# A change to a kernel

A Trainium2 kernel in raw Bass. Each change is traced through the code before it is run; then its result is given, and at the end why.

## The inputs

From the reference program:

~~~python
kernel_name = 'mk_early_fusion_d1_tok_img512_r4_da41ed'
~~~

The reference program's inputs, by name, type and shape:

~~~text
x: float32 [128, 3, 176, 208]
txt: float32 [128, 32, 128]
L0_tok_W: float32 [128, 768]
L0_tok_b: float32 [128]
L0_tok_cls_token: float32 [1, 1, 128]
L0_tok_pos_emb: float32 [1, 144, 1]
L0_attn_We1: float32 [128, 256]
L0_attn_be1: float32 [256]
L0_attn_We2: float32 [256, 128]
L0_attn_be2: float32 [128]
L0_attn_Wk1: float32 [128, 256]
L0_attn_bk1: float32 [256]
L0_attn_Wk2: float32 [256, 128]
L0_attn_bk2: float32 [128]
L0_ffn_Wr: float32 [128, 8]
L0_ffn_W1: float32 [8, 128, 512]
L0_ffn_b1: float32 [8, 512]
L0_ffn_W2: float32 [8, 512, 128]
L0_ffn_b2: float32 [8, 128]
~~~

## The kernel

This version passes the check below. Parts that the changes do not touch are left out, as marked.

~~~python
import concourse.bass as bass
from concourse import mybir
from contextlib import ExitStack
import numpy as np
IMGS = 128
PATCHES = 143
TXT = 32
TOK = 1 + PATCHES + TXT
HALF = TOK // 2
D = 128
PK = 6
PAIRS = IMGS // 2
IMG_ROWS1 = 1 + PATCHES - HALF
HID = 256
DA = 64
E = 8
F = 512
FT = F // 128
CAP = 1024
CH = CAP // 128
COLS = 2 * IMGS
BLK = COLS // 128
EPS = 1e-5
GRP = 128 // E
GN = HALF * COLS // GRP
LATE = 32
SPLIT = HALF * (COLS - LATE) // GRP
HI_BITS = 14
LO_BITS = 16
HI_STEPS = HI_BITS // 2
STEPS = (HI_BITS + LO_BITS) // 2
BIG = 1 << 16
RANKED = (0, 1, 3, 4, 5, 6, 7, 2)
LOOK = 4
RING = 3
TW = HALF + 2
def fusion_program(nc, x, txt, tok_w, tok_b, cls, pos, w_up, b_up, w_e2, b_e2, w_kq, b_kq,
                   wr, w1, b1, w2, b2, ident, upto, after, before, group, rank, number, out):
    f32, bf16, i32, u16 = mybir.dt.float32, mybir.dt.bfloat16, mybir.dt.int32, mybir.dt.uint16
    f32r = mybir.dt.float32r
    ALU = mybir.AluOpType
    ACT = mybir.ActivationFunctionType
    AX = mybir.AxisListType
    pair_rows = out.rearrange("(t m) (c p) d -> t p (m c) d", m=2, c=2)
    rows_dram = out.rearrange("i n d -> (i n) d")
    xm_dram = nc.dram_tensor("xm_dram", (IMGS * TOK, D), mybir.dt.float32, kind="Internal").ap()
    xm_pairs = xm_dram.rearrange("(t c p) d -> t p c d", c=4, p=HALF)
    lg_dram = [nc.dram_tensor(name, (E, HALF * n), mybir.dt.float32, kind="Internal").ap()
               for name, n in (("lg_early", COLS - LATE), ("lg_late", LATE))]
    ctx = ExitStack()
    with ctx:
        def sb(name, shape, dt=f32):
            return ctx.enter_context(nc.sbuf_tensor(name, shape, dt))
        def sem(name):
            return ctx.enter_context(nc.semaphore(name))
        ident_s = sb("ident_s", [128, 128])
        upto_s = sb("upto_s", [HALF, HALF])
        after_s = sb("after_s", [HALF, HALF])
        before_s = sb("before_s", [128, 128])
        group_s = sb("group_s", [128, 128])
        rank_u = sb("rank_u", [128, CAP], u16)
        number_s = sb("number_s", [128, CH + BLK])
        upto_b = sb("upto_b", [HALF, HALF], bf16)
        after_b = sb("after_b", [HALF, HALF], bf16)
        ones_b = sb("ones_b", [HALF, HALF], bf16)
        ones_s = sb("ones_s", [128, 128])
        eps_s = sb("eps_s", [128, 8])
        half_s = sb("half_s", [128, 8])
        tokw_s = sb("tokw_s", [128, PK, D])
        tokb_s = sb("tokb_s", [D, 1])
        cls_s = sb("cls_s", [D, 1])
        pos_s = sb("pos_s", [HALF, 2])
        wup_s = sb("wup_s", [D, 4, 128])
        bup_s = sb("bup_s", [128, 4])
        we2_s = sb("we2_s", [128, 2, D])
        be2_s = sb("be2_s", [128, D])
        wkq_s = sb("wkq_s", [128, 2, 128])
        bkq_s = sb("bkq_s", [128, 1])
        wr_s = sb("wr_s", [D, E])
        sizes = (PK * D, PK * D, PK * 2 * PATCHES, PK * 2 * PATCHES, 4 * TOK, 4 * TOK)
        parts = sb("parts", [128, sum(sizes)], f32r)
        ends = np.cumsum((0,) + sizes)
        part = [parts[:, a:b] for a, b in zip(ends[:-1].tolist(), ends[1:].tolist())]
        tokw_hi, tokw_lo = [p.rearrange("p (k d) -> p k d", k=PK) for p in part[0:2]]
        wup_hi = sb("wup_hi", [D, 4, 128], f32r)
        wup_lo = sb("wup_lo", [D, 4, 128], f32r)
        wkq_hi = sb("wkq_hi", [128, 2, 128], f32r)
        wkq_lo = sb("wkq_lo", [128, 2, 128], f32r)
        w1_s = sb("w1_s", [D, E, F])
        b1_s = sb("b1_s", [128, E, FT])
        w2_s = sb("w2_s", [128, E, FT, D])
        b2_s = sb("b2_s", [128, E, D])
        xs = sb("xs", [128, 2, PK, 2 * PATCHES])
        xs_hi, xs_lo = [p.rearrange("p (k n) -> p k n", k=PK) for p in part[2:4]]
        shared = sb("shared", [128, 2 * FT * 512])
        hid = shared[:, 0:8 * TOK].rearrange("p (m n) -> p m n", m=4)
        hT = shared[:, 8 * TOK:12 * TOK].rearrange("p (k m n) -> p k m n", k=2, m=2)
        h0 = shared[0:HALF, 12 * TOK:12 * TOK + 8 * D].rearrange("p (k m c d) -> p k m c d", k=2, m=2, c=2)
        prob = shared[0:HALF, 12 * TOK + 8 * D:16 * TOK + 8 * D].rearrange("p (c k) -> p c k", c=4)
        st1 = sb("st1", [HALF, 4, 6])
        mv1 = sb("mv1", [HALF, 4, 2])
        rs1 = sb("rs1", [HALF, 2, 4])
        xn = sb("xn", [HALF, 4, D])
        xnT_hi = sb("xnT_hi", [D, 2 * TOK], f32r)
        xnT_lo = sb("xnT_lo", [D, 2 * TOK], f32r)
        hid_hi, hid_lo = [p.rearrange("p (m n) -> p m n", m=2) for p in part[4:6]]
        kT = sb("kT", [DA, 2 * TOK])
        qT = sb("qT", [DA, 2 * TOK])
        emb = sb("emb", [HALF, 4, D])
        nmax = sb("nmax", [HALF, 4])
        rsum = sb("rsum", [HALF, 4])
        rinv = sb("rinv", [HALF, 4])
        probT = sb("probT", [HALF, 2, 2, TOK])
        h1 = sb("h1", [HALF, 2, 4, D])
        st2 = sb("st2", [HALF, 4, 6])
        mv2 = sb("mv2", [HALF, 4, 2])
        rs2 = sb("rs2", [HALF, 2, 4])
        xm = sb("xm", [HALF, 2, 4, D])
        xmT = sb("xmT", [D, 2 * TOK])
        lg_y = sb("lg_y", [128, E * COLS])
        lg = lg_y[0:HALF, :].rearrange("p (e c) -> p e c", e=E)
        prb = sb("prb", [HALF, E, COLS])
        numbers = sb("numbers", [128, 2 * GN])
        lgs = numbers[:, 0:GN]
        prs = numbers[:, GN:2 * GN]
        hi = sb("hi", [128, GN], u16)
        lo = sb("lo", [128, GN], u16)
        above = sb("above", [128, GN], u16)
        reach = sb("reach", [128, 3, GN], bf16)
        pmax = sb("pmax", [HALF, E])
        spread = sb("spread", [128, 128])
        ngmax = sb("ngmax", [128, E])
        ngown = sb("ngown", [128, 1])
        sum_p = sb("sum_p", [HALF, E])
        pinv = sb("pinv", [128, E])
        thr = sb("thr", [128, 2])
        thr_i = sb("thr_i", [128, 2], i32)
        thr_b = sb("thr_b", [128, 1], i32)
        limit = sb("limit", [HALF, E])
        cand = sb("cand", [128, 3])
        base = sb("base", [128, 3])
        lift = sb("lift", [128, 3])
        bit = sb("bit", [128, 1])
        low = sb("low", [128, 3])
        met = sb("met", [128, 3])
        gain = sb("gain", [128, 1])
        cnt = sb("cnt", [128, 3])
        rows_s = sb("rows_s", [128, 1])
        ngroup_s = sb("ngroup_s", [128, 128])
        cntg = sb("cntg", [HALF, E])
        scan = shared[0:HALF, 0:E * COLS].rearrange("p (e c) -> p e c", e=E)
        gteq = shared[0:HALF, E * COLS:2 * E * COLS].bitcast(bf16).rearrange("p (w e c) -> p w e c", w=2, e=E)
        gt, eq = gteq[:, 0], gteq[:, 1]
        need = sb("need", [HALF, E])
        zero_s = sb("zero_s", [HALF, COLS])
        tie = sb("tie", [HALF, E, COLS], bf16)
        sel = sb("sel", [HALF, E, COLS + 1], bf16)
        dsel = sb("dsel", [HALF, E, COLS], bf16)
        table = sb("table", [128, E, BLK, TW], bf16)
        tot = sb("tot", [128, BLK, E])
        first = sb("first", [128, BLK, E])
        begun = sb("begun", [128, 2, BLK, CAP], bf16)
        passed = sb("passed", [128, CH, HALF], bf16)
        slot = sb("slot", [128, 2, CH])
        place = sb("place", [128, 2, CH])
        row = sb("row", [128, E, CH], i32)
        g = xs[:].rearrange("p s k n -> p (s k n)")[:, 0:RING * CH * D].rearrange("p (e c d) -> p e c d", e=RING, c=CH)
        gT = numbers[:, 0:2 * CH * 128].rearrange("p (k c n) -> p k c n", k=2, c=CH)
        CT = CH * 128
        gT_hi, gT_lo = [parts[:, k * 2 * CT:(k + 1) * 2 * CT].rearrange("p (k c n) -> p k c n", k=2, c=CH)
                        for k in range(2)]
        w1_hi, w1_lo = [parts[:, 4 * CT + k * 2 * F:4 * CT + (k + 1) * 2 * F].rearrange("p (k f) -> p k f", k=2)
                        for k in range(2)]
        vexp = sb("vexp", [128, E, CH])
        val = sb("val", [128, E, CH])
        act1 = shared[:, :].rearrange("p (k f n) -> p k f n", k=2, f=FT)
        y = lg_y[:, :].rearrange("p (k c d) -> p k c d", k=4, c=4)
        B = [ctx.enter_context(nc.psum_tensor(f"bank{n}", [128, 512], f32)) for n in range(8)]
        s_w = sem("weights_loaded")
        s_w2 = sem("late_weights_loaded")
        s_const = sem("constants_made")
        s_wt = sem("patch_weights_loaded")
        s_wh = sem("weights_rounded")
        s_wl = sem("weights_split")
        s_ht0 = sem("class_column_set")
        s_x = [sem("x_loaded_0"), sem("x_loaded_1")]
        s_txt = [sem("txt_loaded_0"), sem("txt_loaded_1")]
        s_xh = sem("x_halves_rounded")
        s_xl = sem("x_halves_split")
        s_pj = [sem("proj_half_done"), sem("proj_done")]
        s_hT = sem("hT_ready")
        s_t0 = sem("h_turned")
        s_h0 = sem("h0_ready")
        s_st1 = sem("stats1_ready")
        s_mv1 = sem("meanvar1_ready")
        s_r1 = [sem("variance1_plus_eps"), sem("rstd1_ready")]
        s_xn = sem("xn_ready")
        s_t1 = sem("xn_turned")
        s_xnT = sem("xnT_rounded")
        s_xnl = sem("xnT_split")
        s_up = sem("up_done")
        s_ra = sem("relu_by_act")
        s_rh = sem("hid_rounded")
        s_rl = [sem("hid_0_split"), sem("hid_1_split")]
        s_kq = sem("kq_done")
        s_k = sem("kT_ready")
        s_q = sem("qT_ready")
        s_em = sem("emb_done")
        s_emb = sem("emb_ready")
        s_sc = sem("scores_done")
        s_nm = sem("nmax_ready")
        s_exp = sem("exp_done")
        s_ta = sem("prob_turned")
        s_pa = sem("probT_by_act")
        s_pd = sem("probT_by_dve")
        s_ri = sem("rinv_ready")
        s_o = sem("attention_done")
        s_h1 = sem("h1_ready")
        s_st2 = sem("stats2_ready")
        s_mv2 = sem("meanvar2_ready")
        s_r2 = [sem("variance2_plus_eps"), sem("rstd2_ready")]
        s_xm = sem("xm_ready")
        s_t2 = sem("xm_turned")
        s_xmT = sem("xmT_ready")
        s_l = sem("logits_done")
        s_lg = sem("logits_kept")
        s_out = [sem("rows_stored_0"), sem("rows_stored_1")]
        s_xs = [sem("xm_stored_0"), sem("xm_stored_1")]
        b_ls = sem("logits_in_scratch")
        b_ll = sem("logits_by_group")
        b_pm = sem("group_max_ready")
        b_sp = sem("spread_ready")
        b_sT = sem("spread_turned")
        b_ng = sem("ngmax_ready")
        b_no = sem("ngown_ready")
        b_ps = sem("prs_ready")
# ... lines 237 to 281 left out
        NW = 11
        NL = 10
        def slot16(t, par):
            return 8 * (t - par) + 16
        def wait(eng, s, value):
            if not isinstance(value, int) or value > 0:
                eng.wait_ge(s, value)
        def steps(eng, step):
            for t in range(-2, 2):
                step(t, t % 2)
            with eng.Fori(2, PAIRS - 5, 2) as i:
                step(i, 0)
                step(i + 1, 1)
            for t in range(PAIRS - 4, PAIRS + 2):
                step(t, t % 2)
        def there(t):
            return not isinstance(t, int) or 0 <= t < PAIRS
        def product(pe, to, w_hi, w_lo, x_hi, x_lo, start, stop):
            pe.matmul(to, w_lo, x_hi, start=start, stop=False)
            pe.matmul(to, w_hi, x_hi, start=False, stop=False)
            return pe.matmul(to, w_hi, x_lo, start=False, stop=stop)
        def looked_up(e):
            return B[6:8] if e < LOOK else B[0:2]
        UP = [B[2], B[3], B[4], B[6]]
# ... lines 306 to 308 left out
            def load_x(t, par):
                wait(sp, s_xl, 2 * t - 2)
                sp.dma_start(xs[:, par], x[t]).then_inc(s_x[par], 16)
# ... lines 312 to 318 left out
            def load_txt(t, par):
                wait(sp, s_h1, t - 1)
                sp.dma_start(h0[IMG_ROWS1:HALF, par, :, 1, :], txt[t]).then_inc(s_txt[par], 16)
            def store(t, par):
                wait(sp, s_h1, t + 1)
                sp.dma_start(pair_rows[t], h1[:, par]).then_inc(s_out[par], 16)
# ... lines 325 to 330 left out
            def store_xm(t, par):
                wait(sp, s_xm, t + 1)
                sp.dma_start(xm_pairs[t], xm[:, par]).then_inc(s_xs[par], 16)
            def step(t, par):
                if there(t + 3):
                    load_x(t + 3, 1 - par)
                if there(t - 1):
                    store_xm(t - 1, 1 - par)
                store(t, par)
                if there(t + 2):
                    load_txt(t + 2, par)
# ... lines 342 to 347 left out
            def to_scratch(part, cols):
                sp.dma_start(lg_dram[part].rearrange("e (p c) -> p e c", p=HALF), lg[:, :, cols]).then_inc(b_ls, 16)
            def by_group(part, cols):
                sp.wait_ge(b_ls, 16 * (part + 1))
                sp.dma_start(lgs[:, cols], lg_dram[part].rearrange("e (k n) -> (e k) n", k=GRP)).then_inc(b_ll, 16)
# ... lines 353 to 364 left out
        def _(pe):
            pe.wait_ge(s_wl, 1)
            def project(t, par, half):
                pe.wait_ge(s_xl, 2 * t + 1 + half)
                if half == 0:
                    wait(pe, s_hT, t - 1)
                    wait(pe, s_lg, t - 4)
                for k in range(3 * half, 3 * half + 3):
                    last = product(pe, B[par][:, 0:2 * PATCHES], tokw_hi[:, k, :], tokw_lo[:, k, :],
                                   xs_hi[:, k, :], xs_lo[:, k, :], k == 0, k == PK - 1)
                last.then_inc(s_pj[half], 1)
            def turn_h(t, par):
                pe.wait_ge(s_hT, t + 1)
                wait(pe, s_h1, t - 1)
                if isinstance(t, int) and t == 0:
                    pe.wait_ge(s_w, 16 * NW)
                    pe.wait_ge(s_wl, 2)
# ... lines 382 to 388 left out
            def turn_rows(bank, src, done):
                for c in range(4):
                    last = pe.transpose(bank[:, c * HALF:(c + 1) * HALF], src[:, c, :],
                                        ident_s[0:HALF, 0:HALF])
                last.then_inc(done, 1)
            def up(t):
                pe.wait_ge(s_xnl, t + 1)
                for m in range(4):
                    if m == 0:
                        wait(pe, s_pa, t)
                    if m == 1:
                        wait(pe, s_pd, t)
                    product(pe, UP[m][:, 0:2 * TOK], wup_hi[:, m, :], wup_lo[:, m, :], xnT_hi[:],
                            xnT_lo[:], True, True).then_inc(s_up, 1)
            def keys(t):
                for m in range(2):
                    pe.wait_ge(s_rl[m], t + 1)
                    last = product(pe, B[2][:, 0:2 * TOK], wkq_hi[:, m, :], wkq_lo[:, m, :],
                                   hid_hi[:, m, :], hid_lo[:, m, :], m == 0, m == 1)
                last.then_inc(s_kq, 1)
            def embed(t):
                pe.wait_ge(s_ra, 4 * t + 4)
                wait(pe, s_h1, t)
                for c in range(4):
                    for m in range(2):
                        last = pe.matmul(B[7][0:HALF, c * D:(c + 1) * D],
                                         hid[:, 2 + m, c * HALF:(c + 1) * HALF], we2_s[:, m, :],
                                         start=(m == 0), stop=(m == 1))
                last.then_inc(s_em, 1)
# ... lines 418 to 430 left out
            def turn_xm(t, par):
                wait(pe, s_hT, t + 4 if not isinstance(t, int) else min(t + 4, PAIRS))
                wait(pe, s_lg, t - 1)
                pe.wait_ge(s_xm, t + 1)
                turn_rows(B[1 - par], xm[:, par], s_t2)
            def logits(t, par):
                pe.wait_ge(s_xmT, t + 1)
                for c in range(4):
                    last = pe.matmul(B[1 - par][0:HALF, 384 + c * E:384 + (c + 1) * E],
                                     xmT[:, c * HALF:(c + 1) * HALF], wr_s[:], start=True, stop=True)
                last.then_inc(s_l, 1)
            def turn_prob(t):
                for m in range(2):
                    pe.wait_ge(s_exp, 2 * t + 1 + m)
                    for kh in range(2):
                        for qh in range(2):
                            last = pe.transpose(
                                B[2 + m][0:HALF, kh * TOK + qh * HALF:kh * TOK + (qh + 1) * HALF],
                                prob[:, 2 * m + qh, kh * HALF:(kh + 1) * HALF],
                                ident_s[0:HALF, 0:HALF])
                    last.then_inc(s_ta, 1)
            def attend(t):
                pe.wait_ge(s_emb, t + 1)
                for m in range(2):
                    pe.wait_ge(s_pa if m == 0 else s_pd, t + 1)
                    for qh in range(2):
                        c = 2 * m + qh
                        for kh in range(2):
                            last = pe.matmul(B[7 - 2 * m][0:HALF, qh * D:(qh + 1) * D],
                                             probT[:, m, kh, qh * HALF:(qh + 1) * HALF],
                                             emb[:, 2 * m + kh, :], start=(kh == 0), stop=(kh == 1))
                    last.then_inc(s_o, 1)
# ... lines 463 to 490 left out
            def turn_spread(n):
                pe.wait_ge(b_sp, n)
                rows = HALF if n == 1 else 128
                pe.transpose(B[n % 2][:, 0:rows], spread[0:rows, :], ident_s[0:rows, 0:rows]).then_inc(b_sT, 1)
# ... lines 495 to 508 left out
            def tie_ranks(e):
                pe.matmul(B[e][0:HALF, 0:COLS], after_b[:], eq[:, e, :], start=True, stop=True)
                pe.matmul(B[e][0:HALF, COLS:2 * COLS], ones_b[:], eq[:, e, :], start=True,
                          stop=True).then_inc(b_rk, 1)
# ... lines 513 to 539 left out
            def lookup(e):
# ... lines 541 to 544 left out
                if e >= LOOK:
                    pe.wait_ge(c_ve, e - LOOK + 2)
                    pe.wait_ge(c_gT, 2 * (e - LOOK + 2))
                for c in range(CH):
                    for b in range(BLK):
                        last = pe.matmul(looked_up(e)[c // 4][:, (c % 4) * 96:(c % 4) * 96 + TW],
# ... lines 551 to 555 left out
            def turn_gathered(e):
                pe.wait_ge(c_g[e % RING], 16 * CH * (e // RING + 1))
                if e == 0:
                    pe.wait_ge(b_ta, 1 + E // 2)
# ... lines 560 to 563 left out
                for q in range(2):
                    for c in range(4):
                        last = pe.transpose(B[q][:, c * 128:(c + 1) * 128], g[:, e % RING, 4 * q + c, :],
                                            ident_s[:])
                    last.then_inc(c_t, 1)
            def val_logits(e):
                pe.wait_ge(c_gT, 2 * e + 2)
                for c in range(CH):
                    last = pe.matmul(B[0][:, c:c + 1], gT[:, e % 2, c, :], wr_s[:, e:e + 1],
                                     start=True, stop=True)
                last.then_inc(c_v, 1)
            def expert_up(n):
                e, q = n // 2, n % 2
                pe.wait_ge(c_gp, e + 1)
                for f in range(FT):
                    k = n * FT + f
                    cols = slice(f * 128, (f + 1) * 128)
                    if k >= 4:
                        pe.wait_ge(c_ge, k - 3)
                    product(pe, B[2 + k % 4][:, :], w1_hi[:, e % 2, cols], w1_lo[:, e % 2, cols],
                            gT_hi[:, e % 2, 4 * q:4 * q + 4, :], gT_lo[:, e % 2, 4 * q:4 * q + 4, :],
                            True, True).then_inc(c_up, 1)
# ... lines 586 to 601 left out
            for n in range(2 * E):
                ahead = n // 2 + 1 if n % 2 == 0 and n // 2 + 1 < E else None
                expert_up(n)
                if ahead is not None:
# ... lines 606 to 608 left out
                if ahead is not None:
                    val_logits(ahead)
                if n % 2 == 1 and n // 2 + LOOK < E:
                    lookup(n // 2 + LOOK)
            expert_down(2 * E - 1)
        @block.scalar
        def _(act):
            def round_x(t, par, half):
                act.wait_ge(s_x[par], slot16(t, par))
                wait(act, s_pj[half], t)
                part = slice(3 * half, 3 * half + 3)
                act.copy(xs_hi[:, part, :], xs[:, par, part, :]).then_inc(s_xh, 1)
            def keep_hT(t, par):
                act.wait_ge(s_pj[1], t + 1)
                wait(act, s_t0, t - 1)
                act.activation(hT[:, par, :, 1:1 + PATCHES],
                               B[par][:, 0:2 * PATCHES].rearrange("p (m n) -> p m n", m=2),
                               ACT.Identity, bias=tokb_s[:]).then_inc(s_hT, 1)
            def relus(t):
                for m in range(4):
                    act.wait_ge(s_up, 4 * t + 1 + m)
                    wait(act, s_rl[m] if m < 2 else s_em, t)
                    act.activation(hid[:, m, :], UP[m][:, 0:2 * TOK], ACT.Relu,
                                   bias=bup_s[:, m:m + 1]).then_inc(s_ra, 1)
                    if m < 2:
                        act.wait_ge(s_ra, 4 * t + 1 + m)
                        wait(act, s_kq, t)
                        act.copy(hid_hi[:, m, :], hid[:, m, :]).then_inc(s_rh, 1)
            def keep_k(t):
                act.wait_ge(s_kq, t + 1)
                wait(act, s_sc, 2 * t)
                act.activation(kT[:], B[2][0:DA, 0:2 * TOK], ACT.Identity,
                               bias=bkq_s[0:DA, :]).then_inc(s_k, 1)
            def keep_xmT(t, par):
                act.wait_ge(s_t2, t + 1)
                wait(act, s_l, t)
                act.copy(xmT[:], B[1 - par][:, 0:2 * TOK]).then_inc(s_xmT, 1)
            def keep_logits(t, par):
                act.wait_ge(s_l, t + 1)
                act.copy(lg[:, :, bass.ds(4 * t, 4)].rearrange("p e c -> p c e"),
                         B[1 - par][0:HALF, 384:384 + 4 * E].rearrange("p (c e) -> p c e", c=4)
                         ).then_inc(s_lg, 1)
            def exps(t):
                for m in range(2):
                    act.wait_ge(s_nm, 2 * t + 1 + m)
                    if m == 0:
                        wait(act, s_ta, 2 * t)
                        wait(act, s_ri, t)
                    for c in range(2):
                        k = 2 * m + c
                        last = act.activation(prob[:, k, :], B[4 + m][0:HALF, c * TOK:(c + 1) * TOK],
                                              ACT.Exp, bias=nmax[:, k:k + 1],
                                              accum_out=rsum[:, k:k + 1])
                    last.then_inc(s_exp, 1)
            def keep_probT(t):
                act.wait_ge(s_ta, 2 * t + 1)
                wait(act, s_o, 2 * t)
                act.copy(probT[:, 0, :, :], B[2][0:HALF, 0:2 * TOK].rearrange("p (k q) -> p k q", k=2)
                         ).then_inc(s_pa, 1)
            def keep_xnT(t):
                act.wait_ge(s_t1, t + 1)
                wait(act, s_up, 4 * t)
                act.copy(xnT_hi[:], B[6][:, 0:2 * TOK]).then_inc(s_xnT, 1)
# ... lines 672 to 702 left out
            def count(numbers):
                act.activation(reach[:, 2, :], numbers, ACT.Sign, bias=cand[:, 2:3], scale=-1.0,
                               accum_out=cnt[:, 2:3]).then_inc(b_cs, 1)
# ... lines 706 to 722 left out
            def keep_gT(e):
                if e >= 2:
                    act.wait_ge(c_gp, e - 1)
                    act.wait_ge(c_v, e - 1)
                for q in range(2):
                    act.wait_ge(c_t, 2 * e + q + 1)
                    act.copy(gT[:, e % 2, 4 * q:4 * q + 4, :], B[q][:].rearrange("p (c n) -> p c n", c=4)
                             ).then_inc(c_gT, 1)
                act.wait_ge(c_v, e + 1)
                act.activation(vexp[:, e, :], B[0][:, 0:CH], ACT.Exp, bias=ngmax[:, e:e + 1]
                               ).then_inc(c_ve, 1)
            act.wait_ge(s_w2, 16 * NL)
            keep_gT(0)
            for n in range(2 * E):
                if n >= 2:
                    act.wait_ge(c_dn, n - 1)
                for f in range(FT):
                    k = n * FT + f
                    act.wait_ge(c_up, k + 1)
                    act.activation(act1[:, n % 2, f, :], B[2 + k % 4][:, :], ACT.Gelu,
                                   bias=b1_s[:, n // 2, f:f + 1]).then_inc(c_ge, 1)
                if n % 2 == 0 and n // 2 + 1 < E:
                    keep_gT(n // 2 + 1)
        @block.vector
        def _(dve):
# ... lines 748 to 765 left out
            def split_hid1(t):
                dve.wait_ge(s_rh, 2 * t + 2)
                dve.tensor_tensor(hid_lo[:, 1, :], hid[:, 1, :], hid_hi[:, 1, :].bitcast(f32),
                                  ALU.subtract).then_inc(s_rl[1], 1)
            def split_xnT(t):
                dve.wait_ge(s_xnT, t + 1)
                dve.tensor_tensor(xnT_lo[:], B[6][:, 0:2 * TOK], xnT_hi[:].bitcast(f32),
                                  ALU.subtract).then_inc(s_xnl, 1)
            def keep_q(t):
                dve.wait_ge(s_kq, t + 1)
                wait(dve, s_sc, 2 * t)
                dve.tensor_scalar(qT[:], B[2][DA:2 * DA, 0:2 * TOK], bkq_s[DA:2 * DA, :], None,
                                  ALU.add).then_inc(s_q, 1)
            def keep_emb(t):
                dve.wait_ge(s_em, t + 1)
                dve.tensor_tensor(emb[:], B[7][0:HALF, :].rearrange("p (c d) -> p c d", c=4),
                                  be2_s[0:HALF, :].unsqueeze(1).to_broadcast([HALF, 4, D]),
                                  ALU.add).then_inc(s_emb, 1)
            def maxima(t, m):
                dve.wait_ge(s_sc, 2 * t + 1 + m)
                wait(dve, s_exp, 2 * t)
                dve.tensor_reduce(nmax[:, 2 * m:2 * m + 2],
                                  B[4 + m][0:HALF, 0:2 * TOK].rearrange("p (c k) -> p c k", c=2),
                                  AX.X, ALU.max, negate=True).then_inc(s_nm, 1)
            def stats(rows, st, s_st):
                for c in range(4):
                    last = dve.bn_stats(st[:, c, :], rows[:, c, :])
                last.then_inc(s_st, 1)
            def stats_there(t, s_st, used):
                wait(dve, used, t)
                dve.wait_ge(s_st, t + 1)
            def mean_variance(st, mv, s_mv):
                for c in range(4):
                    last = dve.bn_aggr(mv[:, c, :], st[:, c, :])
                last.then_inc(s_mv, 1)
            def normalise(t, n, rows, mv, rs, outs, s_r, done):
                dve.wait_ge(s_const, 1)
                dve.wait_ge(s_r, t + 1)
                for c in range(n):
                    last = dve.tensor_scalar(outs[:, c, :], rows[:, c, :], mv[:, c, 0:1],
                                             rs[:, 1, c:c + 1], ALU.subtract, ALU.mult)
                last.then_inc(done, 1)
            def normalise_h0(t, par):
                wait(dve, s_t1, t)
                normalise(t, 4, h0[:, par].rearrange("p m c d -> p (m c) d"), mv1, rs1, xn, s_r1[1], s_xn)
            def normalise_h1(t, par):
                wait(dve, s_t2, t - 1)
                wait(dve, s_xs[par], slot16(t - 2, par))
                normalise(t, 4, h1[:, par], mv2, rs2, xm[:, par], s_r2[1], s_xm)
            def keep_h0(t, par):
                dve.wait_ge(s_t0, t + 1)
                turned = B[5][:, :].rearrange("p (m c d) -> p m c d", m=2, c=2)
                dve.tensor_scalar(h0[:, par, :, 0, :], turned[0:HALF, :, 0, :], pos_s[:, 0:1], None,
                                  ALU.add)
                dve.tensor_scalar(h0[0:IMG_ROWS1, par, :, 1, :], turned[0:IMG_ROWS1, :, 1, :],
                                  pos_s[0:IMG_ROWS1, 1:2], None, ALU.add).then_inc(s_h0, 1)
            def stats_h0(t, par):
                dve.wait_ge(s_h0, t + 1)
                dve.wait_ge(s_txt[par], slot16(t, par))
                stats(h0[:, par].rearrange("p m c d -> p (m c) d"), st1, s_st1)
            def keep_probT(t):
                dve.wait_ge(s_ta, 2 * t + 2)
                wait(dve, s_o, 2 * t)
                dve.tensor_copy(probT[:, 1, :, :],
                                B[3][0:HALF, 0:2 * TOK].rearrange("p (k q) -> p k q", k=2)
                                ).then_inc(s_pd, 1)
                dve.reciprocal(rinv[:], rsum[:]).then_inc(s_ri, 1)
# ... lines 833 to 896 left out
            def start_search(bits):
                step = 1 << (bits - 2)
                dve.memset(bit[:], float(step))
                for k in range(3):
                    dve.memset(lift[:, k:k + 1], (k + 1) * step / 4)
                    dve.memset(base[:, k:k + 1], (k + 1) * step / 4 - (k == 2) / 2)
                    last = dve.memset(cand[:, k:k + 1], (k + 1) * step - (k == 2) / 2)
                last.then_inc(b_in, 1)
            def count(numbers):
                for k in range(2):
                    last = dve.tensor_scalar(reach[:, k, :], numbers, cand[:, k:k + 1], None, ALU.is_ge,
                                             ALU.add, accum_out=cnt[:, k:k + 1])
                last.then_inc(b_ct, 1)
# ... lines 910 to 914 left out
                    dve.wait_ge(b_kb, i)
                    dve.scalar_tensor_tensor(out=cand[:], in0=gain[:].to_broadcast([128, 3]), scalar=bit[:],
                                             in1=base[:], op0=ALU.mult, op1=ALU.add).then_inc(b_ca, 1)
                    dve.scalar_tensor_tensor(out=t, in0=gain[:], scalar=bit[:], in1=t, op0=ALU.mult,
                                             op1=ALU.add).then_inc(b_tu, 1)
                    dve.wait_ge(b_ca, i)
                    if not ends:
                        count(numbers)
                    dve.wait_ge(b_tu, i)
                    dve.tensor_scalar(bit[:], bit[:], 0.25, None, ALU.mult)
                    dve.tensor_scalar(lift[:], lift[:], 0.25, None, ALU.mult).then_inc(b_nx, 1)
                    dve.wait_ge(b_nx, i)
                    dve.scalar_tensor_tensor(out=base[:], in0=lift[:], scalar=t, in1=low[:], op0=ALU.add,
                                             op1=ALU.add).then_inc(b_ba, 1)
                    dve.wait_ge(b_ba, i)
                count(numbers)
                with dve.Fori(first, last) as i:
                    step(i, False)
                step(last, True)
            dve.memset(thr[:], 0.0)
            start_search(HI_BITS)
            dve.wait_ge(b_in, 1)
            dve.wait_ge(b_ps, 1)
            halves = prs[:].bitcast(u16).rearrange("p (n h) -> p h n", h=2)
            dve.tensor_copy(hi[:], halves[:, 1, :]).then_inc(b_hl, 1)
            dve.wait_ge(b_hl, 1)
            search(hi[:], thr[:, 0:1], 1, HI_STEPS)
            start_search(LO_BITS)
            dve.tensor_scalar(above[:], hi[:], thr[:, 0:1], 65535.0, ALU.is_gt, ALU.mult)
            dve.scalar_tensor_tensor(out=lo[:], in0=hi[:], scalar=thr[:, 0:1], in1=halves[:, 0, :],
                                     op0=ALU.is_equal, op1=ALU.mult).then_inc(b_lw, 1)
            dve.wait_ge(b_lw, 1)
            dve.wait_ge(b_in, 2)
            dve.tensor_tensor(lo[:], lo[:], above[:], ALU.max).then_inc(b_lw, 1)
            dve.wait_ge(b_lw, 2)
            search(lo[:], thr[:, 1:2], HI_STEPS + 1, STEPS)
            dve.tensor_copy(thr_i[:], thr[:]).then_inc(b_th, 1)
            dve.wait_ge(b_th, 1)
            dve.scalar_tensor_tensor(out=thr_b[:], in0=thr_i[:, 0:1], scalar=16, in1=thr_i[:, 1:2],
                                     op0=ALU.logical_shift_left, op1=ALU.bitwise_or).then_inc(b_th, 1)
            dve.wait_ge(b_th, 2)
            dve.tensor_copy(spread[:].bitcast(i32), thr_b[:].to_broadcast([128, 128])).then_inc(b_sp, 1)
            dve.wait_ge(b_su, 1)
            dve.reciprocal(pinv[:], B[2][:, 0:E]).then_inc(b_pi, 1)
            dve.wait_ge(b_sT, 3)
            dve.tensor_copy(limit[:].bitcast(i32), B[1][0:HALF, 0:128:GRP].bitcast(i32)).then_inc(b_th, 1)
            dve.wait_ge(b_th, 3)
            dve.wait_ge(b_pi, 1)
            for e in range(E):
                last = dve.tensor_scalar(eq[:, e, :], prb[:, e, :], limit[:, e:e + 1], None, ALU.is_equal)
            last.then_inc(b_eq, 1)
            for e in range(E):
                last = dve.tensor_scalar(gt[:, e, :], prb[:, e, :], limit[:, e:e + 1], None, ALU.is_gt,
                                         ALU.add, accum_out=cntg[:, e:e + 1])
            last.then_inc(b_gt, 1)
            for k, e in enumerate(RANKED):
                if k == E - 1:
                    dve.wait_ge(b_ga, 1)
                    dve.tensor_scalar(need[:], B[2][0:HALF, 0:E], -1.0, float(CAP - BIG), ALU.mult,
                                      ALU.add).then_inc(b_nd, 1)
                dve.wait_ge(b_rk, k + 1)
                last = dve.tensor_tensor_scan(scan[:, e, :], zero_s[:], B[e][0:HALF, COLS:2 * COLS], 0.0,
                                              ALU.add, ALU.add)
            last.then_inc(b_sc, 1)
            dve.wait_ge(b_sc, 1)
            dve.wait_ge(b_nd, 1)
            for e in range(E):
                last = dve.scalar_tensor_tensor(out=tie[:, e, :], in0=scan[:, e, :], scalar=need[:, e:e + 1],
                                                in1=B[e][0:HALF, 0:COLS], op0=ALU.subtract, op1=ALU.is_le)
            last.then_inc(b_sc, 1)
            dve.wait_ge(b_sc, 2)
            dve.wait_ge(b_gt, 1)
            dve.tensor_tensor(sel[:, :, 1:], tie[:], gt[:], ALU.add).then_inc(b_se, 1)
            dve.wait_ge(b_se, 1)
            dve.tensor_tensor(dsel[:], sel[:, :, 1:], sel[:, :, 0:COLS], ALU.subtract).then_inc(b_se, 1)
            dve.wait_ge(b_tb, 1)
            dve.tensor_copy(tot[:], B[4][:, 0:2 * E].rearrange("p (b e) -> p b e", b=BLK)).then_inc(b_ta, 1)
            dve.tensor_copy(table[:, :, :, HALF], B[4][:, 2 * E:4 * E].rearrange("p (b e) -> p e b", b=BLK))
            dve.tensor_copy(table[:, :, :, HALF + 1],
                            number_s[:, CH:CH + BLK].unsqueeze(1).to_broadcast([128, E, BLK]))
            dve.wait_ge(b_tb, 2)
            def keep_table(k):
                dve.tensor_copy(table[:, 2 * k:2 * k + 2, :, 0:HALF],
                                B[k][:, 0:4 * HALF].rearrange("p (e b n) -> p e b n", e=2, b=BLK)
                                ).then_inc(b_ta, 1)
            keep_table(0)
            dve.wait_ge(b_pf, 1)
            dve.tensor_copy(first[:], B[5][:, 0:2 * E].rearrange("p (b e) -> p b e", b=BLK)).then_inc(b_fr, 1)
            dve.wait_ge(b_fr, 1)
            def columns_begun(e):
                if e >= 2:
                    dve.wait_ge(b_lo, e - 1)
                for b in range(BLK):
                    last = dve.tensor_scalar(begun[:, e % 2, b, :], rank_u[:], first[:, b, e:e + 1], None,
                                             ALU.is_ge)
                last.then_inc(b_be, 1)
            def find_rows(e):
                k = e % 2
                dve.wait_ge(b_lo, e + 1)
                for q in range(2):
                    looked = looked_up(e)[q][:, 0:384].rearrange("p (c n) -> p c n", c=4)
                    last = dve.tensor_tensor(slot[:, k, 4 * q:4 * q + 4], number_s[:, 4 * q:4 * q + 4],
                                             looked[:, :, HALF], ALU.subtract)
                last.then_inc(b_sl, 1)
                dve.wait_ge(b_sl, e + 1)
                for c in range(CH):
                    at = (c % 4) * 96
                    last = dve.tensor_scalar(passed[:, c, :], looked_up(e)[c // 4][:, at:at + HALF],
                                             slot[:, k, c:c + 1], None, ALU.is_le, ALU.add,
                                             accum_out=place[:, k, c:c + 1])
                last.then_inc(b_pl, 1)
                dve.wait_ge(b_pl, e + 1)
                for q in range(2):
                    looked = looked_up(e)[q][:, 0:384].rearrange("p (c n) -> p c n", c=4)
                    last = dve.scalar_tensor_tensor(out=row[:, e, 4 * q:4 * q + 4],
                                                    in0=looked[:, :, HALF + 1], scalar=float(HALF),
                                                    in1=place[:, k, 4 * q:4 * q + 4], op0=ALU.mult, op1=ALU.add)
                last.then_inc(b_ro, 1)
            columns_begun(0)
            for e in range(LOOK):
                columns_begun(e + 1)
                find_rows(e)
                if e + 1 < E // 2:
                    keep_table(e + 1)
            def split_inputs(e):
                if e >= 2:
                    dve.wait_ge(c_up, 2 * FT * (e - 1))
                dve.tensor_copy(w1_hi[:, e % 2, :], w1_s[:, e, :])
                dve.wait_ge(c_gT, 2 * e + 2)
                dve.tensor_copy(gT_hi[:, e % 2], gT[:, e % 2]).then_inc(c_hr, 1)
                dve.wait_ge(c_hr, e + 1)
                dve.tensor_tensor(w1_lo[:, e % 2, :], w1_s[:, e, :], w1_hi[:, e % 2, :].bitcast(f32), ALU.subtract)
                dve.tensor_tensor(gT_lo[:, e % 2], gT[:, e % 2], gT_hi[:, e % 2].bitcast(f32),
                                  ALU.subtract).then_inc(c_gp, 1)
            def values(e):
                dve.wait_ge(c_ve, e + 1)
                dve.tensor_scalar(val[:, e, :], vexp[:, e, :], pinv[:, e:e + 1], None, ALU.mult
                                  ).then_inc(c_va, 1)
            def weigh(n):
                e, q = n // 2, n % 2
                dve.wait_ge(c_dn, n + 1)
                if n >= 4:
                    dve.wait_ge(c_sc[e % 2], 16 * CH * (e // 2))
                dve.tensor_tensor(y[:, n % 4], B[6 + n % 2][:].rearrange("p (c d) -> p c d", c=4),
                                  b2_s[:, e, :].unsqueeze(1).to_broadcast([128, 4, D]),
                                  ALU.add).then_inc(c_yb, 1)
                dve.wait_ge(c_yb, n + 1)
                dve.wait_ge(c_va, e + 1)
                dve.tensor_tensor(y[:, n % 4], y[:, n % 4],
                                  val[:, e, 4 * q:4 * q + 4].unsqueeze(2).to_broadcast([128, 4, D]),
                                  ALU.mult).then_inc(c_y, 1)
            split_inputs(0)
            values(0)
            for n in range(2 * E):
                if n >= 1:
                    weigh(n - 1)
                if n % 2 == 0 and n // 2 + 1 < E:
                    split_inputs(n // 2 + 1)
                    values(n // 2 + 1)
                if n % 2 == 1 and n // 2 + LOOK < E:
                    find_rows(n // 2 + LOOK)
                    if n // 2 + LOOK + 1 < E:
                        columns_begun(n // 2 + LOOK + 1)
            weigh(2 * E - 1)
        @block.gpsimd
        def _(pool):
            pool.wait_ge(s_const, 1)
            def split_x(t, par, half):
                pool.wait_ge(s_xh, 2 * t + 1 + half)
                part = slice(3 * half, 3 * half + 3)
                pool.tensor_tensor(xs_lo[:, part, :], xs[:, par, part, :], xs_hi[:, part, :].bitcast(f32),
                                   ALU.subtract).then_inc(s_xl, 1)
            def split_hid0(t):
                pool.wait_ge(s_rh, 2 * t + 1)
                pool.tensor_tensor(hid_lo[:, 0, :], hid[:, 0, :], hid_hi[:, 0, :].bitcast(f32),
                                   ALU.subtract).then_inc(s_rl[0], 1)
            def rstd(t, n, mv, rs, s_r):
                pool.tensor_tensor(rs[:, 0, :], mv[:, :, 1], eps_s[0:rs.shape[0], 0:n], ALU.add).then_inc(s_r[0], 1)
                pool.wait_ge(s_r[0], t + 1)
                pool.tensor_tensor(rs[:, 1, :], rs[:, 0, :], half_s[0:rs.shape[0], 0:n], ALU.pow).then_inc(s_r[1], 1)
            def step(t, par):
                if there(t + 1):
                    pool.wait_ge(s_mv1, t + 2)
                    wait(pool, s_xn, t + 1)
                    rstd(t + 1, 4, mv1, rs1, s_r1)
                if there(t + 3):
                    split_x(t + 3, 1 - par, 0)
                    split_x(t + 3, 1 - par, 1)
                if there(t + 1):
                    split_hid0(t + 1)
                if there(t):
                    pool.wait_ge(s_mv2, t + 1)
                    wait(pool, s_xm, t)
                    rstd(t, 4, mv2, rs2, s_r2)
            split_x(0, 0, 0)
            split_x(0, 0, 1)
            steps(pool, step)
            for par in range(2):
                pool.wait_ge(s_xs[par], 16 * (PAIRS // 2))
                pool.wait_ge(s_out[par], 16 * (PAIRS // 2))
            def gather(e):
                pool.wait_ge(b_ro, e + 1)
                if e >= RING:
                    pool.wait_ge(c_t, 2 * (e - RING) + 2)
                for c in range(CH):
                    pool.indirect_dma_start(out=g[:, e % RING, c, :], out_offset=None, in_=xm_dram,
                                            in_offset=bass.IndirectOffsetOnAxis(ap=row[:, e, c:c + 1], axis=0)
                                            ).then_inc(c_g[e % RING], 16)
            def add_rows(n):
                e, q = n // 2, n % 2
                pool.wait_ge(c_y, n + 1)
                if q == 0 and e >= 1:
                    pool.wait_ge(c_sc[(e - 1) % 2], 16 * CH * ((e - 1) // 2 + 1))
                for c in range(4):
                    pool.indirect_dma_start(out=rows_dram, in_=y[:, n % 4, c, :], in_offset=None,
                                            out_offset=bass.IndirectOffsetOnAxis(
                                                ap=row[:, e, 4 * q + c:4 * q + c + 1], axis=0),
                                            compute_op=ALU.add).then_inc(c_sc[e % 2], 16)
            for e in range(RING):
                gather(e)
            for e in range(E):
                if e + RING < E:
                    gather(e + RING)
                add_rows(2 * e)
                add_rows(2 * e + 1)
            for k in range(2):
                pool.wait_ge(c_sc[k], 16 * CH * (E // 2))
def kernel(x, txt, L0_tok_W, L0_tok_b, L0_tok_cls_token, L0_tok_pos_emb, L0_attn_We1, L0_attn_be1,
           L0_attn_We2, L0_attn_be2, L0_attn_Wk1, L0_attn_bk1, L0_attn_Wk2, L0_attn_bk2, L0_ffn_Wr,
           L0_ffn_W1, L0_ffn_b1, L0_ffn_W2, L0_ffn_b2):
    import numpy as np
    import concourse.bacc as bacc
    from concourse.bass_utils import run_bass_kernel_spmd
    def a(v):
        return np.asarray(v)
    def tiles(v, n):
        return v.reshape((n, 128) + v.shape[1:]).swapaxes(0, 1)
    p = a(x).reshape(PAIRS, 2, 3, 11, 16, 13, 16).transpose(0, 4, 6, 2, 1, 3, 5)
    p = p.reshape(PAIRS, PK, 128, 2 * PATCHES).transpose(0, 2, 1, 3)
    pos = a(L0_tok_pos_emb).reshape(1 + PATCHES)
    pos2 = np.zeros((HALF, 2), pos.dtype)
    pos2[:, 0] = pos[:HALF]
    pos2[:IMG_ROWS1, 1] = pos[HALF:]
    w_up = np.concatenate([a(L0_attn_Wk1), a(L0_attn_We1)], 1).reshape(D, 4, 128)
    b_up = np.concatenate([a(L0_attn_bk1), a(L0_attn_be1)]).reshape(4, 128).T
    n = np.arange(128)
    ins = {
        "x": p,
        "txt": a(txt).reshape(PAIRS, 2, TXT, D).transpose(0, 2, 1, 3),
        "tok_w": tiles(a(L0_tok_W).T, PK),
        "tok_b": a(L0_tok_b).reshape(D, 1),
        "cls": a(L0_tok_cls_token).reshape(D, 1),
        "pos": pos2,
        "w_up": w_up,
        "b_up": b_up,
        "w_e2": tiles(a(L0_attn_We2), 2),
        "b_e2": np.broadcast_to(a(L0_attn_be2), (128, D)),
        "w_kq": tiles(a(L0_attn_Wk2), 2),
        "b_kq": a(L0_attn_bk2).reshape(128, 1),
        "wr": a(L0_ffn_Wr),
        "w1": a(L0_ffn_W1).transpose(1, 0, 2),
        "b1": a(L0_ffn_b1).reshape(E, FT, 128).transpose(2, 0, 1),
        "w2": a(L0_ffn_W2).reshape(E, FT, 128, D).transpose(2, 0, 1, 3),
        "b2": np.broadcast_to(a(L0_ffn_b2), (128, E, D)),
        "ident": np.eye(128, dtype=np.float32),
        "upto": (n[:HALF, None] <= n[None, :HALF]).astype(np.float32),
        "after": (n[:HALF, None] > n[None, :HALF]) + BIG * np.eye(HALF, dtype=np.float32),
        "before": (n[:, None] < n[None, :]).astype(np.float32),
        "group": (n[:, None] // GRP == n[None, :] // GRP).astype(np.float32),
        "rank": np.broadcast_to(np.arange(CAP, dtype=np.uint16), (128, CAP)),
        "number": np.concatenate([n[:, None] + 128 * np.arange(CH)[None, :],
                                  n[:, None] + 128 * np.arange(BLK)[None, :] > 0], 1).astype(np.float32),
    }
    ins = {"in_" + k: np.ascontiguousarray(v) for k, v in ins.items()}
    nc = bacc.Bacc("TRN2", target_bir_lowering=False, num_devices=1)
    args = [nc.dram_tensor(k, v.shape, mybir.dt.from_np(v.dtype), kind="ExternalInput").ap()
            for k, v in ins.items()]
    out = nc.dram_tensor("out", (IMGS, TOK, D), mybir.dt.float32, kind="ExternalOutput").ap()
    fusion_program(nc, *args, out)
    r = run_bass_kernel_spmd(nc, [ins], core_ids=[0])
    return r.results[0]["out"]
~~~

## The check

Each version is built for the chip and then run in the instruction-level simulator with its race detector on. The run must end, and the outputs must be finite and agree with the reference within bounds. A version can fail by a data race, a semaphore race, a deadlock, NaN or inf, wrong values, a read of memory that it has not written, or a refusal by the build. The simulator fills memory that was never written with NaN and refuses most reads of bytes that still belong to an earlier tile.

## Change 1, to the kernel above

~~~diff
--- before.py
+++ after.py
@@ -33,6 +33,7 @@
 RANKED = (0, 1, 3, 4, 5, 6, 7, 2)
 LOOK = 4
 RING = 3
+AHEAD = 2
 TW = HALF + 2
 def fusion_program(nc, x, txt, tok_w, tok_b, cls, pos, w_up, b_up, w_e2, b_e2, w_kq, b_kq,
                    wr, w1, b1, w2, b2, ident, upto, after, before, group, rank, number, out):
@@ -1112,11 +1113,11 @@
             for par in range(2):
                 pool.wait_ge(s_xs[par], 16 * (PAIRS // 2))
                 pool.wait_ge(s_out[par], 16 * (PAIRS // 2))
-            def gather(e):
+            def gather(e, chunks):
                 pool.wait_ge(b_ro, e + 1)
                 if e >= RING:
                     pool.wait_ge(c_t, 2 * (e - RING) + 2)
-                for c in range(CH):
+                for c in chunks:
                     pool.indirect_dma_start(out=g[:, e % RING, c, :], out_offset=None, in_=xm_dram,
                                             in_offset=bass.IndirectOffsetOnAxis(ap=row[:, e, c:c + 1], axis=0)
                                             ).then_inc(c_g[e % RING], 16)
@@ -1130,13 +1131,13 @@
                                             out_offset=bass.IndirectOffsetOnAxis(
                                                 ap=row[:, e, 4 * q + c:4 * q + c + 1], axis=0),
                                             compute_op=ALU.add).then_inc(c_sc[e % 2], 16)
-            for e in range(RING):
-                gather(e)
+            for e in range(AHEAD):
+                gather(e, range(CH))
             for e in range(E):
-                if e + RING < E:
-                    gather(e + RING)
-                add_rows(2 * e)
-                add_rows(2 * e + 1)
+                for q in range(2):
+                    add_rows(2 * e + q)
+                    if e + AHEAD < E:
+                        gather(e + AHEAD, range(4 * q, 4 * q + 4))
             for k in range(2):
                 pool.wait_ge(c_sc[k], 16 * CH * (E // 2))
 def kernel(x, txt, L0_tok_W, L0_tok_b, L0_tok_cls_token, L0_tok_pos_emb, L0_attn_We1, L0_attn_be1,
~~~

### Trace

1. The diff, hunk by hunk.
- Hunk 1 adds the constant `AHEAD = 2`. `RING` stays 3, so `g` keeps three slots of [128, CH, D] inside `xs`, and `c_g` is still indexed by `e % RING`.
- Hunk 2 gives `gather` a `chunks` argument. It touches `g[:, e % RING, c, :]`, `row[:, e, c]` and `c_g[e % RING]` (+16 per chunk). The waits on `b_ro` and `c_t` now run once per call.
- Hunk 3 issues gathers 0 and 1 up front instead of 0, 1 and 2. Then, per half q, it issues `add_rows(2 * e + q)` followed by chunks 4q..4q+3 of gather e+2. It touches `c_y`, `c_sc`, `c_g` and the Pool queue order.

2. Coverage of the chunks. For e = 0, q = 0 gives `gather(2, range(0, 4))` and q = 1 gives `gather(2, range(4, 8))`. A middle trip, e = 3, gives gather 5 in two halves. The last trip with a gather is e = 5, which fetches gather 7, and e = 6 and 7 fail `e + AHEAD < E`. Each of the eight experts gets eight chunks once, so each `c_g` slot still rises by 16 * 8 = 128 per expert. The totals that `16 * CH * (e // RING + 1)` expects (128, 256, 384) are unchanged.

3. Is slot reuse in `g` still safe? Gather 3 writes slot 0, which gather 0 filled. `if e >= RING: pool.wait_ge(c_t, 2 * (e - RING) + 2)` asks for c_t >= 2, and both `last.then_inc(c_t, 1)` of `turn_gathered(0)` come after every transpose that reads slot 0. TensorE matmuls complete in program order, as the Trainium skill's tensor engine page states, so the slot is free. Both half calls carry the wait.

4. Can two experts' increments mix on one `c_g` semaphore? Gathers 0 and 3 share `c_g[0]`. Gather 3 starts only after c_t >= 2, and `turn_gathered(0)` itself waited for c_g[0] >= 128. All of gather 0 has landed before gather 3's first +16, so a full count stays unambiguous. Half a gather gives only 64, and the PE wait is for the whole 128.

5. Are the indices ready? `pool.wait_ge(b_ro, e + 1)` for gather 2 asks for 3. `find_rows(2)` runs in the DVE loop `for e in range(LOOK)` before `split_inputs(0)`, so it depends on nothing from the expert phase. For gather 4, `find_rows(4)` runs at DVE n = 1 after `weigh(0)`, while Pool reaches gather 4 only after `add_rows(4)`, which is later. That wait is met.

6. What does the new place of gather 2 depend on? The Pool queue is now gather 0, gather 1, `add_rows(0)`, gather 2 chunks 0-3, `add_rows(1)`, gather 2 chunks 4-7. `add_rows(1)` opens with `pool.wait_ge(c_y, n + 1)`, that is c_y >= 2. Chunks 4-7 of gather 2 cannot be issued before c_y reaches 2. Before the change, gather 2 was issued with no wait on `c_y`.

7. Who raises c_y to 2? `weigh(1)` does, through `.then_inc(c_y, 1)`. On DVE it is the first call at n = 2, ahead of `split_inputs(2)`. So DVE's own order does not close a loop. `weigh(1)` starts with `dve.wait_ge(c_dn, n + 1)`, that is c_dn >= 2, which is the end of `expert_down(1)` on the PE.

8. Where does `expert_down(1)` stand on the PE relative to `turn_gathered(2)`? The printed loop is `expert_up(n)`, then `if ahead is not None:`, then lines 606 to 608 left out, then `if ahead is not None:` again with `val_logits(ahead)`. The three unseen lines must hold a body for the first `if`, and something outside it, or the condition would not be tested a second time. The printed tail `expert_down(2 * E - 1)` after the loop shows that the loop runs `expert_down` one step behind, for n - 1. `val_logits(ahead)` waits for c_gT >= 2 * ahead + 2, which ACT raises only after `turn_gathered(ahead)`, so that call must precede `val_logits(ahead)`. The structure fits `turn_gathered(ahead)` under the first `if`, then a guarded `expert_down(n - 1)`. The lines themselves are not shown, so this order is an inference from the frame around them.

9. First trips with that order.
- PE n = 0: `expert_up(0)`, `turn_gathered(1)` on c_g[1] >= 128, met by the upfront gather 1, then `val_logits(1)`.
- PE n = 1: `expert_up(1)`, then `expert_down(0)`, c_dn = 1. DVE `weigh(0)` gives c_y = 1. Pool passes `add_rows(0)` and issues chunks 0-3 of gather 2, so c_g[2] reaches 64.
- PE n = 2: `expert_up(2)` waits for c_gp >= 2, met by `split_inputs(1)` at DVE n = 0. For k = 8 to 11 it waits for c_ge up to 8, met by ACT's gelus of n = 1. It then reaches `turn_gathered(2)`: `pe.wait_ge(c_g[e % RING], 16 * CH * (e // RING + 1))`, c_g[2] >= 128.

10. Does c_g[2] ever pass 64? The missing chunks sit behind `add_rows(1)`, which needs c_y >= 2. That needs `weigh(1)`, which needs c_dn >= 2. That needs `expert_down(1)`, which is behind `turn_gathered(2)` on the PE. The wait is a semaphore wait in the PE stream, and matmuls start in program order; the pull-ahead that the skill describes is for LDWEIGHTS, so it does not run `expert_down(1)` early. The ring PE, Pool, DVE, PE is closed.

11. Could ACT or another route break it? ACT at n = 2 waits for c_dn >= 1, finishes its gelus and then blocks in `keep_gT(2)` on c_t >= 5. It adds nothing to `c_y` or `c_dn`. No other printed line increments c_g[2].

12. The same ring before the change: gather 2 preceded every `add_rows`, and gather 3 stood ahead of `add_rows(0)` with only c_t >= 2 and `b_ro` to meet. `turn_gathered(3)` at PE n = 4 therefore never waited on c_y. The lead of three experts kept the ring open, and the lead of two with the second half behind `add_rows(2 * e + 1)` removes that slack.

13. Other places. The scatter order and the c_sc wait in `add_rows` are unchanged: at n = 2, q = 0, e = 1 it waits for c_sc[0] >= 128, with eight scatters issued earlier. `xm_dram` is only read by gathers while scatters go to `out`, so interleaving them makes no memory conflict. No operand shape or space changes.

14. Weighing. Slot reuse, the counts and the indices all close on printed lines. The one fault is the cycle at PE n = 2: `turn_gathered(2)` against `expert_down(1)` through `add_rows(1)`. It does not depend on timing, only on the order in lines 606 to 608, which the repeated `if` strongly implies. The forecast is a hang in the expert phase, with c_g[2] held at 64.

Verdict before the run: it deadlocks (chance of passing: 8 in 100).

### Result

The version deadlocked.

~~~text
DeadlockException: Deadlock detected!
simulate(): machine quiescent with 10 timeline(s) still parked — deadlock:
  Core 0: DVE waits for PE, PE waits for PL, PL waits for DVE.
  The program has branches, so an instruction said to be still to come may never run.
  Core 0: DVE is stuck at I-3691 (TensorTensor, kernel.py:1059): expert_down_done (Sem209) is 1 and must be >= 2. PE I-1429 (Matmult, kernel.py:596) would add 1, but comes 26 instructions after I-1402, where PE is stuck; 14 more instructions would add to it.
  Core 0: PE is stuck at I-1402 (EventSemaphore, just before kernel.py:567): gathered_2 (Sem199) is 64 and must be >= 128. PL I-4142 (DMACopy, kernel.py:1121) would add 16, but comes 9 instructions after I-4128, where PL is stuck; 11 more instructions would add to it.
  Core 0: PL is stuck at I-4128 (RegisterMove, just before kernel.py:1130): y_ready (Sem211) is 1 and must be >= 2. DVE I-3694 (TensorTensor, kernel.py:1064) would add 1, but comes 2 instructions after I-3691, where DVE is stuck; 14 more instructions would add to it.
  Core 0: ACT is stuck at I-2611 (TensorCopy, kernel.py:730): gathered_turned 
~~~

## Trying a fix

Step 10 found this ring. PE at I-1402 holds `gathered_2` at 64 of 128, Pool at I-4128 holds `y_ready` at 1 of 2, and DVE at I-3691 holds `expert_down_done` at 1 of 2. Each half gather must precede its `add_rows`.

~~~diff
--- before.py
+++ after.py
@@ -1136,7 +1136,7 @@
             for e in range(E):
                 for q in range(2):
-                    add_rows(2 * e + q)
                     if e + AHEAD < E:
                         gather(e + AHEAD, range(4 * q, 4 * q + 4))
+                    add_rows(2 * e + q)
             for k in range(2):
                 pool.wait_ge(c_sc[k], 16 * CH * (E // 2))
~~~

Chunks 4-7 of gather e + 2 now follow only `add_rows(2 * e)`. It needs c_y >= 2e + 1, hence `expert_down(2 * e)`, which likely runs at PE n = 2e + 1, before `turn_gathered(e + 2)` at n = 2e + 2. The slot wait becomes c_t >= 2e, met by `turn_gathered(e - 1)`, and counts stay 128 per expert. The remaining risk is an order in the left-out PE lines, which looks small. Chance of passing: 93 in 100.

The patched version passed the check.

The pass confirms that the ring is open; the patched version was not run on a chip. This is a cure: it keeps the lead of two and the split. "Each half gather must precede its `add_rows`" is too strong: the ring needed only chunks 4 to 7 moved. Chunks 0 to 3 could stay after `add_rows(2 * e)`, which now queues behind them. The forecast's place for `expert_down(2 * e)` rests on left-out lines.

## Why change 1 failed

The deciding rule is the code's: each queue runs its waits in order, and no other increment can fill the missing count. Before the change, gathers 0 to 3 stood ahead of every `add_rows`, and each later gather followed only the scatters of experts at least four back. The Trainium skill's page on debugging hangs names an unsatisfiable set of semaphore waits as a cause, so a chip would hang too; this was not run.

The trace in hindsight. Steps 6 to 10 decided it, with the right cause, the right engines and the right stuck value.

Step 3 has one false detail: "both `last.then_inc(c_t, 1)` of `turn_gathered(0)` come after every transpose that reads slot 0". The first follows four of the eight; only the second follows all eight. The wait for 2 still protects the slot.

Step 8 rested on left-out lines and said so. The message settles that doubt, since the PE stands at a wait that precedes the Matmult of `expert_down(1)`. Step 11's halt of ACT in `keep_gT(2)` agrees with the message as well.

To carry over. When a prefetch is shortened or split and its pieces are placed behind a wait for results on the same queue, follow that wait back through every producer that it depends on, and check that none of their engines must first pass a wait for a count that only the pieces behind it can complete. Do so for the last piece, not only the first.
